# A change to a kernel

A Trainium2 kernel in raw Bass for eight cores. Each change is traced through the code before it is run; then its result is given, and at the end why.

## The inputs

The reference program's inputs, by name, type and shape, before any split over the cores:

~~~text
L0_attn_x: float32 [2, 8192, 1024]
L0_attn_Wq: float32 [1024, 1024]
L0_attn_bq: float32 [1024]
L0_attn_Wk: float32 [1024, 1024]
L0_attn_bk: float32 [1024]
L0_attn_We: float32 [16, 200, 20]
L0_attn_Wr: float32 [16, 200, 20]
L0_attn_Wc: float32 [40, 64]
L0_attn_bc: float32 [64]
L0_attn_Wo: float32 [1024, 1024]
L0_attn_bo: float32 [1024]
L0_ffn_w_gate: float32 [2816, 1024]
L0_ffn_w_up: float32 [2816, 1024]
L0_ffn_w_down: float32 [1024, 2816]
L1_attn_Wi: float32 [1024, 1024]
L1_attn_Wf: float32 [1024, 1024]
L1_attn_Wg: float32 [1024, 1024]
L1_attn_conv_i: float32 [1024, 4]
L1_attn_conv_f: float32 [1024, 4]
L1_attn_g_norm_weight: float32 [1024]
L1_attn_Wo: float32 [1024, 1024]
L1_ffn_We: float32 [8, 1024, 1024]
L1_ffn_be: float32 [8, 1024]
L1_ffn_Wg: float32 [1024, 8]
L1_ffn_bg: float32 [8]
~~~

## The kernel

This version passes the check below. Parts that the changes do not touch are left out, as marked.

~~~python
import numpy as np
import concourse.bass as bass
import concourse.mybir as mybir
from concourse.alu_op_type import AluOpType
from concourse.bass_utils import run_bass_kernel_spmd
F32 = mybir.dt.float32
BF16 = mybir.dt.bfloat16
F16 = mybir.dt.float16
I32 = mybir.dt.int32
AF = mybir.ActivationFunctionType
AX = mybir.AxisListType
ALU = AluOpType
D = 1024
KC = D // 128
H = 16
DKH = 64
LOWR = 20
LEN = 200
LEN2 = LEN - 128
IFF = 2816
ICH = IFF // 128
NEXP = 8
WARM = 128
SIXTH = float(np.float32(1.0 / 6.0) * np.float32(1.0 + 2.0 ** -22))
# ... lines 25 to 36 left out
def build_program(T_MAIN):
    TP = WARM + T_MAIN
    NT = TP // 128
    NTM = T_MAIN // 128
    GRA = _split(TP, 512)
    GRM = _split(T_MAIN, 512)
    NSL = _split(IFF, 512)
    nc = bass.Bass("TRN2", target_bir_lowering=False)
    pin = {}
    def din(name, shape):
        pin[name] = nc.dram_tensor(name, list(shape), F32, kind="ExternalInput").ap()
    din("xin", (TP, D)); din("xg", (LEN, D)); din("mwarm", (128, 1))
# ... lines 49 to 53 left out
    din("Wifg", (KC * 128, 3 * D)); din("Wo1", (128, KC * D))
    din("conv_i", (128, KC * 4)); din("conv_f", (128, KC * 4))
    din("gnw", (128, KC))
    din("WeE", (NEXP * 128, KC * D)); din("beE", (128, D))
    din("WgE", (128, KC * NEXP)); din("bgE", (1, NEXP))
    yout = nc.dram_tensor("y", [T_MAIN, D], F32, kind="ExternalOutput").ap()
    s_scr = nc.dram_tensor("s_scr", [TP, D], F32, kind="Internal").ap()
    wd_scr = nc.dram_tensor("wd_scr", [128, ICH * D], BF16, kind="Internal").ap()
# ... lines 62 to 67 stand in the diff
    def alloc(group, name, shape, dtype=F32):
        g = nc.sbuf_tensor(name, list(shape), dtype)
        groups.setdefault(group, []).append(g)
        return g.__enter__()
    def free_group(group):
        for g in reversed(groups.pop(group)):
            g.__exit__(None, None, None)
    sems = {}
    def sm(name):
        if name not in sems:
            sems[name] = nc.semaphore(name).__enter__()
        return sems[name]
    def wt(e, name, v):
        if v > 0:
            e.wait_ge(sm(name), v)
    pp = [nc.psum_tensor("pp%d" % i, [128, 512], F32).__enter__() for i in range(8)]
# ... lines 84 to 95 left out
    wg1_sb = alloc("AB", "wg1_sb", (128, KC * NEXP), BF16)
    R = 3
# ... lines 98 to 120 left out
    free_group("W1")
# ... lines 122 to 125 left out
    free_group("A2")
    free_group("A")
    HR = 3
# ... lines 129 to 134 left out
    xst = alloc("B", "xst", (128, D), BF16)
    xr = [alloc("B", "xr%d" % i, (128, D)) for i in range(2)]
    free_group("B")
    free_group("AB")
    NB = 2 * NTM + NEXP - 1
# ... lines 140 to 146 left out
    xn1T = alloc("D", "xn1T", (128, KC * TP), BF16)
    wim = [alloc("D", "wim%d" % i, (128, D), BF16) for i in range(3)]
# ... lines 149 to 151 left out
    be8 = alloc("D", "be8", (NEXP, D), BF16)
    ohb = alloc("D", "ohb", (NEXP, NB), BF16)
    tok_i = alloc("D", "tok_i", (128, NB), I32)
    alp_s = alloc("D", "alp_s", (128, NB))
    exp_i = alloc("D", "exp_i", (1, NB), I32)
# ... lines 157 to 161 left out
    rmsv = alloc("D", "rmsv", (128, NTM))
    yb = [xbuf2[:, 512 * i:512 * (i + 1)] for i in range(3)]
    xsT = xbuf2[:, 1536:2048].bitcast(BF16)
# ... lines 165 to 170 stand in the diff
    rev8 = alloc("E1", "rev8", (128, NEXP))
    thr = alloc("E1", "thr", (128, NTM))
    io_r = alloc("E1", "io_r", (128, 128))
    io_b = alloc("E1", "io_b", (128, NB))
# ... lines 175 to 199 left out
    ge7 = alloc("E1", "ge7", (128, NB * (NEXP - 1)))
    ex_f = alloc("E1", "ex_f", (128, NB))
    al12 = alloc("E1", "al12", (128, NC))
    al_h = alloc("E1", "al_h", (128, NC), BF16)
    al_l = alloc("E1", "al_l", (128, NC), BF16)
    a_all = alloc("E1", "a_all", (128, NC * 128), BF16)
    b_eq = alloc("E1", "b_eq", (128, NC * NB), BF16)
# ... lines 207 to 212 stand in the diff
    PARTS = [(g, w) for g in range(5) for w in range(3 if g > 0 else 2)]
    def block_after(m, g, w):
        p = PARTS.index((g, w))
        if EM0 <= m < EM0 + EMN and p > 0:
            return 13 * (m - EM0) + p - 1
        return None
    def by_dram(k):
        return k // 5 < EM0 + EMN
    def og_count(k, par):
        return sum(1 for j in range(par, k + 1, 3) if j % 5 > 0 and by_dram(j))
    HB = [(0, 1024), (1024, 1024), (2048, 768)]
    NPRE = 8
    GP = 2
# ... lines 226 to 228 left out
    units += [("X", 0, 0), ("X", 1, 0)]
    for t in range(NT):
        units.append(("H", t, 0))
        if t + 2 < NT:
            units.append(("X", t + 2, 0))
        units += [("H", t, 1), ("H", t, 2)]
    NU = len(units)
    at = {u: i for i, u in enumerate(units)}
    def width(i):
        kind, a, b = units[min(i, NU - 1)]
        return HB[b][1] if kind in ("H", "V") else D
# ... lines 240 to 248 left out
    def blocks(ap, c=128):
        return ap.rearrange("p (j c) -> p j c", c=c)
    def seg(j2, c, base, w):
        return blocks(j2[:, :], c)[:, :, base:base + w]
# ... lines 253 to 261 left out
    GRL = [(0, WARM)] + [(WARM + 512 * i, 512) for i in range(T_MAIN // 512)]
    def o_count(k):
        return 4 * (k // 5) + k % 5
    TB = [pp[6][:, :].bitcast(BF16), pp[7][:, :].bitcast(BF16)]
# ... lines 266 to 278 left out
    for t in range(NT):
# ... lines 280 to 286 left out
        if t + 2 < NT:
            jobs.append(("u", at[("X", t + 2, 0)]))
# ... lines 289 to 291 left out
    jn = {j: n for n, j in enumerate(jobs)}
# ... lines 293 to 297 left out
    def sp_program(e):
        e.dma_start(out=xbuf2[0:128, 0:D], in_=pin["xg"][0:128, :]).then_inc(sm("xg_ld"), 16)
        e.dma_start(out=xbuf2[0:LEN2, D:2 * D], in_=pin["xg"][128:LEN, :]).then_inc(sm("xg_ld"), 16)
        def unit_load(i):
            if i >= NU:
                return
            kind, a, b = units[i]
            if kind not in ("W", "V"):
                return
            if kind == "W":
                src = pin[("wg_nat", "wu_nat")[a]][128 * b:128 * (b + 1), :]
            else:
                src = pin["wd_nat"][128 * a:128 * (a + 1), HB[b][0]:HB[b][0] + HB[b][1]]
            wt(e, "u_round", i - R + 1)
            e.dma_start(out=ubuf[i % R][:, 0:width(i)], in_=src).then_inc(sm("w_ld%d" % (i % R)), 16)
        def v_store(i):
# ... lines 314 to 317 left out
            e.wait_ge(sm("tj_out"), jn[("u", i)] + 1)
            e.dma_start(out=blocks(wd_scr[:, :], D)[:, 8 * b:8 * b + n, 128 * a:128 * (a + 1)],
                        in_=blocks(vst[:, 0:128 * n])).then_inc(sm("vst_st"), 16)
        def x_load(n):
            t = n % NT
            e.dma_start(out=XB[n % 2], in_=pin["xin"][128 * t:128 * (t + 1), :]).then_inc(sm("x_ld%d" % (n % 2)), 16)
        for i in range(R):
            unit_load(i)
        e.dma_start(out=mwarm_sb[:], in_=pin["mwarm"][:]).then_inc(sm("mwarm_ld"), 16)
        e.dma_start(out=bc_sb[:], in_=pin["bc"][:]).then_inc(sm("bc_ld"), 16)
# ... lines 328 to 352 left out
        def s_load(t):
            e.dma_start(out=s_b[t % 2][:], in_=s_scr[128 * t:128 * (t + 1), :]).then_inc(sm("s_ld%d" % (t % 2)), 16)
            e.dma_start(out=xr[t % 2][:], in_=pin["xin"][128 * t:128 * (t + 1), :]).then_inc(sm("xr_ld%d" % (t % 2)), 16)
# ... lines 356 to 358 left out
        def xn1_store(t):
            e.wait_ge(sm("tj_out"), jn[("x1", t)] + 1)
            e.dma_start(out=blocks(xn1_scr[:, :], TP)[:, :, 128 * t:128 * (t + 1)],
                        in_=blocks(xst[:, :])).then_inc(sm("xn1_st"), 16)
# ... lines 363 to 369 left out
        for t in range(NT):
# ... lines 371 to 373 left out
            if t >= 4:
                xn1_store(t - 4)
            if t >= 3:
                xn1_rows(t - 3)
                e.wait_ge(sm("x1_st%d" % ((t - 3) % 2)), 16 * ((t - 3) // 2 + 1))
# ... lines 379 to 385 stand in the diff
        e.dma_start(out=gnw_sb[:], in_=pin["gnw"][:]).then_inc(sm("conv_ld"), 16)
        def xn1T_load(g):
            go, gn = GRL[g]
# ... lines 389 to 411 stand in the diff
            m, o = k // 5, T_MAIN * (k // 5) + GRL[k % 5][0] - WARM
            e.wait_ge(sm("o_full"), o_count(k))
            e.dma_start(out=oT_scr[:, o:o + 512], in_=slg[k % 3][:]).then_inc(sm("og_st%d" % (k % 3)), 16)
# ... lines 415 to 419 left out
        for m in range(EM0 + EMN):
            for g, w in PARTS:
                if w == 0:
                    og_store(5 * m + g - 2)
                b = block_after(m, g, w)
# ... lines 425 to 438 stand in the diff
            e.dma_start(out=XB[T % 2], in_=x1_scr[WARM + 128 * T:WARM + 128 * (T + 1), :]).then_inc(
                sm("xd_ld%d" % (T % 2)), 16)
            if T >= 2:
# ... lines 442 to 448 left out
    def act_program(e):
        def unit_cut(i):
            e.wait_ge(sm("u_norm"), i + 1)
            if i >= R:
                e.wait_ge(sm("tj_mm"), jn[("u", i - R)] + 1)
# ... lines 454 to 462 left out
        def x_norm(t):
            e.wait_ge(sm("ln0_b"), t + 1)
            if t > 0:
                e.wait_ge(sm("tj_mm"), jn[("xn", t - 1)] + 1)
            e.activation(out=xnbf[:], in_=XB[t % 2], func=AF.Identity, bias=ln_ab[:, 2 * t + 1:2 * t + 2],
                         scale=ln_ab[:, 2 * t:2 * t + 1]).then_inc(sm("xnbf_full"), 1)
        def out(job):
            n = jn[job]
            what, i = job
            src, w = TB[bank(n)], D
            e.wait_ge(sm("tj_mm"), n + 1)
# ... lines 474 to 477 left out
            if what == "xn":
                dst = blocks(xnT[i % 2][:, :])
            elif what == "q" or what == "k":
# ... lines 481 to 490 stand in the diff
                if kind == "W":
                    dst = seg((wgT, wuT)[a], IFF, 128 * b, 128)
                elif kind == "V":
                    v = v_no(i)
                    wt(e, "vst_st", 16 * v)
                    dst = blocks(vst[:, 0:w])
                elif kind == "X":
                    wt(e, "gu_mm", 6 * (a - 1))
                    dst = blocks(xqT[a % 2][:, :])
                else:
                    wt(e, "d_mm", 2 * (a - HR + 1))
                    dst = blocks(hqT[a % HR][:, HB[b][0]:HB[b][0] + w])
            e.activation(out=dst, in_=blocks(src[:, 0:w]), func=AF.Copy).then_inc(sm("tj_out"), 1)
        def q_square(t):
            for n in range(2):
                e.wait_ge(sm("q_mm"), 2 * t + n + 1)
                wt(e, "q_ss", t)
                e.activation(out=sq_t[:, 512 * n:512 * (n + 1)], in_=pp[n][:], func=AF.Square).then_inc(sm("q_sq"), 1)
        def k_square(t):
            for n in range(2):
                e.wait_ge(sm("k_mm"), 2 * t + n + 1)
                wt(e, "k_ss", t)
# ... lines 513 to 522 left out
        def s_out(t, n):
            e.wait_ge(sm("s_mm"), 2 * t + n + 1)
            wt(e, "s_st", 16 * t)
# ... lines 526 to 536 left out
        for half, blk in enumerate((ablk, bblk)):
            e.wait_ge(sm("fill"), 3)
            e.wait_ge(sm("ab_mm"), half + 1)
            for par in range(2):
                e.activation(out=blocks(blk[64 * par:64 * (par + 1), :])[:, :, 64 * par:64 * (par + 1)],
                             in_=blocks(pp[4 + half][64 * par:64 * (par + 1), :], DKH),
# ... lines 543 to 551 left out
        def head_root(t):
            e.wait_ge(sm("q_ss"), t + 1)
            e.wait_ge(sm("k_ss"), t + 1)
            wt(e, "kn_full", t)
# ... lines 556 to 591 left out
        def h_silu(t, s):
# ... lines 593 to 597 left out
            e.wait_ge(sm("gu_mm"), 6 * t + s + 1)
            e.activation(out=ubuf[i % R][:, c:c + n], in_=pp[2 * (s % GP)][:, 0:n], func=AF.Silu).then_inc(sm("h_silu"), 1)
        def unit_src(i):
            kind, a, b = units[i]
# ... lines 602 to 616 left out
        def ln1_norm(t):
            e.wait_ge(sm("ln1_b"), t + 1)
            if t > 0:
                e.wait_ge(sm("tj_mm"), jn[("x1", t - 1)] + 1)
# ... lines 621 to 692 left out
        def part_out(m, g, w):
# ... lines 694 to 703 left out
            e.wait_ge(sm(nm + "_mm"), k + 1)
# ... lines 705 to 722 left out
        def gates(k):
            gn = GRL[k % 5][1]
            e.wait_ge(sm("conv_i"), 3 * (k + 1))
            e.activation(out=ci[k % 3][:, 0:gn], in_=ci[k % 3][:, 0:gn], func=AF.Silu).then_inc(sm("i_silu"), 1)
            e.wait_ge(sm("conv_f"), 3 * (k + 1))
            e.activation(out=cf[k % 2][:, 0:gn], in_=cf[k % 2][:, 0:gn], func=AF.Sigmoid).then_inc(sm("f_sig"), 1)
# ... lines 729 to 734 left out
        def xs_out(b):
# ... lines 736 to 739 left out
            e.activation(out=xsT, in_=TB[1], func=AF.Copy).then_inc(sm("xsT_full"), 1)
# ... lines 741 to 772 left out
    def dve_program(e):
# ... lines 774 to 784 left out
        def inc(ins):
            ins.then_inc(sm("q_step"), 1)
            step[0] += 1
# ... lines 788 to 796 left out
        def ln_finish(p, slot, nm, i):
# ... lines 798 to 801 left out
            e.tensor_scalar(out=b, in0=mv[0:p, 0:1], scalar1=a, scalar2=-1.0, op0=ALU.mult,
                            op1=ALU.mult).then_inc(sm(nm + "_b"), 1)
            return a, b
        def unit_ready(i):
            kind, t, j = units[i]
# ... lines 807 to 811 left out
            else:
                for s in (2 * j, 2 * j + 1):
# ... lines 814 to 816 left out
                    e.tensor_tensor(out=part, in0=part, in1=pp[2 * (s % GP) + 1][:, 0:n],
                                    op=ALU.mult).then_inc(sm("h_mul"), 1)
                e.wait_ge(sm("h_mul"), 6 * t + 2 * j + 2)
            wt(e, "u_full", i - R + 1)
        def unit_step(i, norm=True, rounding=True):
            F, r = width(i), i % R
# ... lines 823 to 845 left out
            if norm:
                e.wait_ge(sm("q_step"), n0)
                e.tensor_tensor(out=blocks(ubuf[r][:, 0:F], 16), in0=blocks(ubuf[r][:, 0:F], 16),
                                in1=each16(uam[i % 2], nb), op=ALU.mult).then_inc(sm("u_norm"), 1)
# ... lines 850 to 854 left out
        for i, p in ((0, 128), (1, LEN2)):
# ... lines 856 to 860 left out
            e.tensor_scalar(out=(qn_bf, kn_bf)[i][0:p, :], in0=x, scalar1=a, scalar2=b,
                            op0=ALU.mult, op1=ALU.add).then_inc(sm("xng_full"), 1)
# ... lines 863 to 871 left out
        for t in range(NT):
# ... lines 873 to 887 left out
            for c, (nm, dst) in enumerate((("q", qn_bf), ("k", kn_bf))):
                if t > 0:
                    e.wait_ge(sm("tj_mm"), jn[(nm, t - 1)] + 1)
                for n in range(2):
                    ins = e.tensor_tensor(out=blocks(dst[:, 512 * n:512 * (n + 1)], DKH),
# ... lines 893 to 895 left out
                ins.then_inc(sm(nm + "n_full"), 1)
# ... lines 897 to 905 left out
        for i in range(NWA, NU):
            unit_step(i)
            kind, t, j = units[i]
# ... lines 909 to 921 left out
        def conv(m, g):
            k, (go, gn) = 5 * m + g, GRL[g]
            for tap in range(3):
                for raw, cb, csb, nm in ((rawi, ci, conv_i_sb, "i"), (rawf, cf, conv_f_sb, "f")):
# ... lines 926 to 934 left out
                    e.scalar_tensor_tensor(out=cb[k % ring][:, 0:gn], in0=raw[k % 2][:, tap:tap + gn],
                                           scalar=csb[:, 4 * m + tap:4 * m + tap + 1], in1=cb[k % ring][:, 0:gn],
                                           op0=ALU.mult, op1=ALU.add).then_inc(sm("conv_" + nm), 1)
# ... lines 938 to 940 left out
        def gate_scan(k):
            gn = GRL[k % 5][1]
            e.wait_ge(sm("i_silu"), k + 1)
            e.wait_ge(sm("f_sig"), k + 1)
            e.scalar_tensor_tensor(out=ci[k % 3][:, 0:gn], in0=cf[k % 2][:, 0:gn], scalar=-1.0,
                                   in1=ci[k % 3][:, 0:gn], op0=ALU.add, op1=ALU.mult).then_inc(sm("gate"), 1)
# ... lines 947 to 952 left out
            e.tensor_tensor_scan(out=ci[k % 3][:, 0:gn], data0=cf[k % 2][:, 0:gn], data1=ci[k % 3][:, 0:gn],
                                 initial=init, op0=ALU.mult, op1=ALU.add).then_inc(sm("scan"), 1)
            e.wait_ge(sm("scan"), k + 1)
            e.tensor_copy(out=hc[:, k % 2:k % 2 + 1], in_=ci[k % 3][:, gn - 1:gn]).then_inc(sm("hc"), 1)
        def gated(k):
# ... lines 958 to 961 left out
            if by_dram(k):
                dst = slg[k % 3][:]
            else:
                e.wait_ge(sm("e_mm"), 2 * NB)
                dst = oT[:, T_MAIN * m + o:T_MAIN * m + o + 512]
            e.scalar_tensor_tensor(out=dst, in0=ci[k % 3][:], scalar=ngnw[:, m:m + 1], in1=slg[k % 3][:],
                                   op0=ALU.mult, op1=ALU.mult).then_inc(sm("o_full"), 1)
# ... lines 969 to 979 left out
        inc(e.tensor_reduce(out=zm1[:], in_=zb(z_sb[:, :]), axis=AX.X, op=ALU.max))
        chk()
        for zs, zm, oh in ((z_sb, zm1, oh1), (z2, zm2, oh2)):
            inc(e.tensor_tensor(out=zb(w8[:, :]), in0=zb(zs[:, :]), in1=over(zm), op=ALU.is_ge))
            chk()
            inc(e.tensor_tensor(out=zb(w8[:, :]), in0=zb(w8[:, :]), in1=each_t(rev8), op=ALU.mult))
            chk()
            inc(e.tensor_reduce(out=first[:], in_=zb(w8[:, :]), axis=AX.X, op=ALU.max))
# ... lines 988 to 990 left out
            if oh is oh1:
                inc(e.scalar_tensor_tensor(out=z2[:], in0=oh1[:], scalar=-1e30, in1=z_sb[:], op0=ALU.mult,
                                           op1=ALU.add))
                chk()
                inc(e.tensor_reduce(out=zm2[:], in_=zb(z2[:, :]), axis=AX.X, op=ALU.max))
# ... lines 996 to 999 left out
        inc(e.tensor_tensor_scan(out=cum[:], data0=rmask[:], data1=pp[4][:, 128:256], initial=0.0, op0=ALU.mult,
                                 op1=ALU.add))
        chk()
        inc(e.tensor_tensor(out=more[:].rearrange("p (c t) -> p c t", t=NTM),
                            in0=cum[:].rearrange("p (c t) -> p c t", t=NTM)[:, :, NTM - 1:NTM].broadcast_to(
                                [128, NEXP, NTM]),
                            in1=thr[:, :].unsqueeze(1).broadcast_to([128, NEXP, NTM]), op=ALU.is_gt))
        inc(e.tensor_tensor(out=slot[:], in0=cum[:], in1=pp[4][:, 128:256], op=ALU.subtract))
        chk()
        inc(e.tensor_reduce(out=pc[:], in_=more[:].rearrange("p (c t) -> p c t", t=NTM), axis=AX.X, op=ALU.add))
        inc(e.tensor_tensor(out=slot[:], in0=slot[:], in1=pp[4][:, 0:128], op=ALU.add))
        chk()
        inc(e.tensor_tensor_scan(out=cinc[:], data0=one8[:], data1=pc[:], initial=0.0, op0=ALU.mult, op1=ALU.add))
        chk()
        inc(e.tensor_tensor(out=base[:], in0=cinc[:], in1=pc[:], op=ALU.subtract))
        inc(e.tensor_tensor(out=ge7[:].rearrange("p (b c) -> p b c", c=NEXP - 1),
                            in0=io_b[:, :].unsqueeze(2).broadcast_to([128, NB, NEXP - 1]),
                            in1=cinc[:, 0:NEXP - 1].unsqueeze(1).broadcast_to([128, NB, NEXP - 1]), op=ALU.is_ge))
        chk()
        inc(e.scalar_tensor_tensor(out=slot[:].rearrange("p (c t) -> p c t", t=NTM),
                                   in0=base[:, :].unsqueeze(2).broadcast_to([128, NEXP, NTM]), scalar=128.0,
# ... lines 1021 to 1027 stand in the diff
            inc(e.tensor_tensor(out=zb(w8[:, :]), in0=zb(oh[:, :]), in1=ze(slot[:, :]), op=ALU.mult))
            chk()
            inc(e.tensor_reduce(out=posf[:, NTM * c:NTM * (c + 1)], in_=zb(w8[:, :]), axis=AX.X, op=ALU.add))
            chk()
        inc(e.tensor_copy(out=pos_i[:], in_=posf[:]))
        chk()
        inc(e.tensor_scalar(out=blk_i[:], in0=pos_i[:], scalar1=7, scalar2=None, op0=ALU.logical_shift_right))
        inc(e.tensor_scalar(out=row_i[:], in0=pos_i[:], scalar1=127, scalar2=None, op0=ALU.bitwise_and))
        chk()
        inc(e.tensor_copy(out=blk_f[:], in_=blk_i[:]))
        inc(e.tensor_copy(out=row_f[:], in_=row_i[:]))
        e.wait_ge(sm("z_exp"), 1)
        inc(e.tensor_scalar(out=zm1[:], in0=zm2[:], scalar1=1.0, scalar2=None, op0=ALU.add))
        chk()
        inc(e.reciprocal(out=al12[:, 0:NTM], in_=zm1[:]))
        chk()
        inc(e.tensor_tensor(out=al12[:, NTM:NC], in0=al12[:, 0:NTM], in1=zm2[:], op=ALU.mult))
        chk()
        inc(e.tensor_copy(out=al_h[:], in_=al12[:]))
        chk()
        inc(e.tensor_tensor(out=al_l[:], in0=al12[:], in1=al_h[:], op=ALU.subtract))
        inc(e.tensor_tensor(out=blocks(a_all[:, :]), in0=io_r[:, :].unsqueeze(1).broadcast_to([128, NC, 128]),
                            in1=row_f[:, :].unsqueeze(2).broadcast_to([128, NC, 128]), op=ALU.is_equal))
        inc(e.tensor_tensor(out=blocks(b_eq[:, :], NB), in0=io_b[:, :].unsqueeze(1).broadcast_to([128, NC, NB]),
                            in1=blk_f[:, :].unsqueeze(2).broadcast_to([128, NC, NB]), op=ALU.is_equal))
        chk()
        b4 = blocks(b_all[:, :], 4 * NB)
        inc(e.tensor_scalar(out=b4[:, :, 0:NB], in0=blocks(b_eq[:, :], NB), scalar1=io_p[:, 0:1], scalar2=None,
                            op0=ALU.mult))
        for i, col in enumerate((io_t, al_h)):
            inc(e.tensor_tensor(out=b4[:, :, NB * (i + 1):NB * (i + 2)], in0=blocks(b_eq[:, :], NB),
                                in1=col[:, :].unsqueeze(2).broadcast_to([128, NC, NB]), op=ALU.mult))
        chk()
        e.tensor_tensor(out=b4[:, :, 3 * NB:4 * NB], in0=blocks(b_eq[:, :], NB),
                        in1=al_l[:, :].unsqueeze(2).broadcast_to([128, NC, NB]),
                        op=ALU.mult).then_inc(sm("rt_in"), 1)
        e.wait_ge(sm("conv_ld"), 48)
        inc(e.tensor_scalar(out=ngnw[:], in0=gnw_sb[:], scalar1=-1.0, scalar2=None, op0=ALU.mult))
        def row_tables():
            e.wait_ge(sm("rt_mm"), 2)
            inc(e.tensor_copy(out=tok4[:], in_=pp[5][:, 0:4 * NB]))
            chk()
            inc(e.scalar_tensor_tensor(out=tok4[:, 0:NB], in0=tok4[:, NB:2 * NB], scalar=128.0, in1=tok4[:, 0:NB],
                                       op0=ALU.mult, op1=ALU.add))
            chk()
            inc(e.tensor_scalar(out=tok_i[:], in0=tok4[:, 0:NB], scalar1=float(WARM), scalar2=None, op0=ALU.add))
            chk()
            e.tensor_tensor(out=alp_s[:], in0=tok4[:, 2 * NB:3 * NB], in1=tok4[:, 3 * NB:4 * NB],
                            op=ALU.add).then_inc(sm("rt_done"), 1)
# ... lines 1077 to 1086 left out
        e.tensor_scalar(out=rmsv[:], in0=pp[3][:, 0:NTM], scalar1=1.0 / D, scalar2=1e-5, op0=ALU.mult,
# ... lines 1088 to 1091 left out
        for T in range(NTM):
            e.wait_ge(sm("g1_full"), T + 1)
            for n in range(2):
                dst = acc[:, D * T + 512 * n:D * T + 512 * (n + 1)]
                e.wait_ge(sm("s1_mm"), 2 * T + n + 1)
                e.scalar_tensor_tensor(out=dst, in0=pp[4 + 2 * (T % 2) + n][:], scalar=rmsv[:, T:T + 1], in1=dst,
                                       op0=ALU.mult, op1=ALU.mult).then_inc(sm("y_mul"), 1)
    def pool_program(e):
# ... lines 1100 to 1103 left out
        for nm, row, col, w in (("bq", 0, 0, D), ("bk", 32, 0, D), ("bo", 64, 0, D), ("bgE", 0, D, NEXP)):
            e.dma_start(out=bias3[row:row + 1, col:col + w], in_=pin[nm][:]).then_inc(sm("bias_ld"), 16)
        for half, (dst, nm) in enumerate(((wel_sb, "WeL"), (wrl_sb, "WrL"))):
            e.dma_start(out=dst[0:128, 0:H * LOWR], in_=pin[nm][0:128, :]).then_inc(sm("wel_ld"), 16)
            e.dma_start(out=dst[0:LEN2, H * LOWR:2 * H * LOWR], in_=pin[nm][128:LEN, :]).then_inc(sm("wel_ld"), 16)
            e.dma_start(out=wc_sb[:, DKH * half:DKH * (half + 1)],
                        in_=pin["Wc"][LOWR * half:LOWR * (half + 1), :]).then_inc(sm("wel_ld"), 16)
        for dst, nm in ((wq_sb, "Wq"), (wk_sb, "Wk"), (wo_sb, "Wo0")):
            e.dma_start(out=dst[:], in_=pin[nm][:]).then_inc(sm(nm + "_ld"), 16)
        e.dma_start(out=wg1_sb[:], in_=pin["WgE"][:]).then_inc(sm("wg1_ld"), 16)
        def unit_scale(i):
            r, nb = i % R, width(i) // 16
            e.wait_ge(sm("u_round"), i + 1)
            out = blocks(ubig[r][:, 0:width(i)], 16)
            e.tensor_tensor(out=out, in0=out, in1=each16(usc[r], nb), op=ALU.mult).then_inc(sm("u_full"), 1)
        def x1_out(t):
            sb = s_b[t % 2]
            e.wait_ge(sm("g_full"), 2 * (t + 1))
            e.wait_ge(sm("s_ld%d" % (t % 2)), 16 * (t // 2 + 1))
            e.tensor_tensor(out=sb[:], in0=sb[:], in1=g_t[:], op=ALU.mult).then_inc(sm("x1_mul"), 1)
            e.wait_ge(sm("x1_mul"), t + 1)
            e.wait_ge(sm("xr_ld%d" % (t % 2)), 16 * (t // 2 + 1))
            e.tensor_tensor(out=sb[:], in0=sb[:], in1=xr[t % 2][:], op=ALU.add).then_inc(sm("x1_full"), 1)
# ... lines 1127 to 1151 stand in the diff
        e.iota(thr[:], [[128, NTM]], base=0, channel_multiplier=0,
               allow_small_or_imprecise_dtypes=True).then_inc(sm("rt_const"), 1)
        e.iota(io_r[:], [[1, 128]], base=0, channel_multiplier=0,
               allow_small_or_imprecise_dtypes=True).then_inc(sm("rt_const"), 1)
        e.iota(io_b[:], [[1, NB]], base=0, channel_multiplier=0,
# ... lines 1157 to 1163 left out
        e.memset(tri[:], 1.0).then_inc(sm("rt_one"), 1)
        e.memset(ones2[:], 1.0).then_inc(sm("rt_one"), 1)
        e.wait_ge(sm("rt_one"), 3)
# ... lines 1167 to 1181 stand in the diff
            wt(e, "xs_tr", b - 1)
# ... lines 1183 to 1198 stand in the diff
        def pair(T, c):
            if T >= NTM:
                return
# ... lines 1202 to 1206 left out
            e.indirect_dma_start(acc[:, D * T:D * (T + 1)], None, y_scr[:, :],
                                 bass.IndirectOffsetOnAxis(ap=pos_i[:, NTM * c + T:NTM * c + T + 1], axis=0),
                                 compute_op=(ALU.add if c == 1 else ALU.bypass)).then_inc(
                                     sm("y%d_ld%d" % (c + 1, T % 4)), 16)
        for T in range(4):
# ... lines 1212 to 1219 stand in the diff
        for T in range(NTM):
            at_ = acc[:, D * T:D * (T + 1)]
            e.wait_ge(sm("y_mul"), 2 * (T + 1))
            e.wait_ge(sm("xd_ld%d" % (T % 2)), 16 * (T // 2 + 1))
            e.tensor_tensor(out=at_, in0=at_, in1=XB[T % 2], op=ALU.add).then_inc(sm("y_full"), 1)
    def pe_program(e):
        def tr(job):
            n = jn[job]
            what, i = job
            b, w = bank(n), D
            wt(e, "tj_out", n - 1)
# ... lines 1231 to 1239 left out
            elif what == "z":
                e.wait_ge(sm("tj_out"), jn[("x1", i)] + 1)
                if i == 1:
                    e.wait_ge(sm("wg1_ld"), 16)
# ... lines 1244 to 1250 stand in the diff
            else:
                e.wait_ge(sm("u_full"), i + 1)
                src, w = ubig[i % R], width(i)
            for c in range(w // 128):
                ins = e.transpose(TB[b][:, 128 * c:128 * (c + 1)], src[:, 128 * c:128 * (c + 1)], ident[:])
            ins.then_inc(sm("tj_mm"), 1)
# ... lines 1257 to 1260 left out
        for half, src in enumerate((wel_sb, wrl_sb)):
            for h in range(H):
# ... lines 1263 to 1265 left out
                ins = e.matmul(out, src[0:LEN2, LOWR * (H + h):LOWR * (H + h + 1)],
                               kn_bf[0:LEN2, DKH * h:DKH * (h + 1)], start=False, stop=True)
                if h % 8 == 7:
                    ins.then_inc(sm("we_mm"), 1)
        for half in range(2):
            e.wait_ge(sm("wet_full"), 2 * half + 2)
            for h in range(H):
                par = h % 2
                ins = e.matmul(pp[4 + half][64 * par:64 * (par + 1), DKH * (h // 2):DKH * (h // 2 + 1)],
# ... lines 1275 to 1277 left out
            ins.then_inc(sm("ab_mm"), 1)
        def proj(out, bias, lhs, w, n, done):
            e.matmul(out[:], sel[:, 128 * bias:128 * (bias + 1)], bias3[:, 512 * n:512 * (n + 1)],
                     start=True, stop=False)
            for k in range(KC):
                ins = e.matmul(out[:], lhs[:, 128 * k:128 * (k + 1)], w[:, D * k + 512 * n:D * k + 512 * (n + 1)],
                               start=False, stop=(k == KC - 1))
            ins.then_inc(sm(done), 1)
        def qk(t):
            e.wait_ge(sm("tj_out"), jn[("xn", t)] + 1)
# ... lines 1288 to 1291 left out
            wt(e, "qn_full", t)
# ... lines 1293 to 1296 left out
            wt(e, "kn_full", t)
            for n in range(2):
                proj(pp[2 + n], 1, xnT[t % 2], wk_sb, n, "k_mm")
        def m(t, half):
            if half == 0:
                e.wait_ge(sm("tj_out"), jn[("k", t)] + 1)
            if t == 0:
                e.wait_ge(sm("ab_full"), 4)
            wt(e, "mT_full", 2 * t + half)
            for j in range(4):
# ... lines 1307 to 1310 left out
                ins = e.matmul(out, bblk[:, 128 * jj:128 * (jj + 1)], knT[t % 2][:, 128 * jj:128 * (jj + 1)],
                               start=False, stop=True)
            ins.then_inc(sm("m_mm"), 1)
        def s_proj(t, n):
# ... lines 1315 to 1317 left out
            wt(e, "s_full", 2 * t + n)
# ... lines 1319 to 1343 left out
        def gate_up(t, s):
# ... lines 1345 to 1349 left out
            if s == 0:
                e.wait_ge(sm("tj_out"), jn[("u", at[("X", t, 0)])] + 1)
            wt(e, "h_mul", g - 1)
            for k in range(KC):
# ... lines 1354 to 1356 left out
                ins = e.matmul(pp[2 * (s % GP) + 1][:, 0:n], lhs, wuT[:, IFF * k + o:IFF * k + o + n],
                               start=(k == 0), stop=(k == KC - 1))
            ins.then_inc(sm("gu_mm"), 1)
        def down(t, half):
# ... lines 1361 to 1363 left out
            if half == 0:
                e.wait_ge(sm("tj_out"), jn[("u", at[("H", t, 2)])] + 1)
                wt(e, "g_full", 2 * t)
            for k in range(11 * half, 11 * half + 11):
                for n in range(2):
                    ins = e.matmul(pp[4 + n][:], hqT[t % HR][:, 128 * k:128 * (k + 1)],
                                   wdT[:, D * k + 512 * n:D * k + 512 * (n + 1)],
                                   start=(k == 0), stop=(k == ICH - 1))
            ins.then_inc(sm("d_mm"), 1)
        def u_tr(kind, t, j):
            tr(("u", at[(kind, t, j)]))
        tr(("u", NWA - 2))
        tr(("u", NWA - 1))
        u_tr("X", 0, 0)
        for t in range(NT):
# ... lines 1379 to 1384 left out
            if t == 0:
                u_tr("X", 1, 0)
# ... lines 1387 to 1399 left out
            if t + 2 < NT:
                u_tr("X", t + 2, 0)
# ... lines 1402 to 1412 left out
        for t in (NT - 2, NT - 1):
            tr(("x1", t))
            tr(("z", t))
# ... lines 1416 to 1424 stand in the diff
            else:
# ... lines 1426 to 1432 stand in the diff
            if k % 5 == 0:
                return
            m, g = k // 5, k % 5
# ... lines 1436 to 1439 left out
            for i in range(4):
                T = 4 * (g - 1) + i
                ins = e.matmul(pp[3][:, T:T + 1], sqb[k % 2][:, 128 * i:128 * (i + 1)], onesb[:],
                               start=False, stop=(k == 5 * KC - 1 and i == 3))
            ins.then_inc(sm("rms_mm"), 1)
        def xs_tr(b):
            if b == NB:
                return
            e.wait_ge(sm("xs_ld%d" % (b % 2)), 16 * (b // 2 + 1))
            wt(e, "xsT_full", b)
            for c in range(KC):
                ins = e.transpose(TB[1][:, 128 * c:128 * (c + 1)], xs[b % 2][:, 128 * c:128 * (c + 1)], ident[:])
# ... lines 1452 to 1461 stand in the diff
                    wt(e, "y_ev", u - 2)
# ... lines 1463 to 1475 stand in the diff
                e.wait_ge(sm("rt_done"), 1)
                xs_tr(0)
            for g, w in PARTS:
# ... lines 1479 to 1490 left out
                if k == 1 and w == 2:
                    e.wait_ge(sm("rt_in"), 2)
                    for i in range(NC):
                        ins = e.matmul(pp[5][:, 0:4 * NB], a_all[:, 128 * i:128 * (i + 1)],
                                       b_all[:, 4 * NB * i:4 * NB * (i + 1)], start=(i == 0), stop=(i == NC - 1))
                    ins.then_inc(sm("rt_mm"), 1)
# ... lines 1497 to 1501 left out
        e.wait_ge(sm("oT_ld"), 16)
        e.wait_ge(sm("o_full"), 4 * KC)
        for T in range(NTM):
            for n in range(2):
                if T < 2:
                    e.wait_ge(sm("y_ev"), 2 * NB)
                else:
                    e.wait_ge(sm("y_mul"), 2 * (T - 2) + n + 1)
                for c in range(KC):
                    ins = e.matmul(pp[4 + 2 * (T % 2) + n][:],
                                   oT[:, T_MAIN * c + 128 * T:T_MAIN * c + 128 * (T + 1)],
                                   wo1[:, D * c + 512 * n:D * c + 512 * (n + 1)],
                                   start=(c == 0), stop=(c == KC - 1))
                ins.then_inc(sm("s1_mm"), 1)
# ... lines 1516 to 1522 left out
def _host_stage(inputs, T_MAIN, L):
    x = np.asarray(inputs["L0_attn_x"], dtype=np.float32)
    B = x.shape[0]
# ... lines 1526 to 1535 left out
    shared = {
# ... lines 1537 to 1542 left out
        "Wifg": np.ascontiguousarray(np.concatenate(
            [cols(f32["L1_attn_W" + c]) for c in "ifg"], axis=2).reshape(KC * 128, 3 * D)),
# ... lines 1545 to 1547 left out
        "WeE": np.concatenate([rows(w) for w in f32["L1_ffn_We"]], axis=0),
        "beE": np.tile(f32["L1_ffn_be"], (128 // NEXP, 1)),
# ... lines 1550 to 1568 left out
def kernel(**inputs):
    T_MAIN, L = 2048, 8192
# ... lines 1571 to 1576 left out
~~~

## The check

Each version is built for the chip and then run in the instruction-level simulator with its race detector on. The run must end, and the outputs must be finite and agree with the reference within bounds. A version can fail by a data race, a semaphore race, a deadlock, NaN or inf, wrong values, a read of memory that it has not written, or a refusal by the build. The simulator fills memory that was never written with NaN and refuses most reads of bytes that still belong to an earlier tile.

## Change 1, to the kernel above

~~~diff
--- before.py
+++ after.py
@@ -62,6 +62,8 @@
     xn1_scr = nc.dram_tensor("xn1_scr", [128, KC * TP], BF16, kind="Internal").ap()
     xn1r_scr = nc.dram_tensor("xn1r_scr", [TP, D], BF16, kind="Internal").ap()
     y_scr = nc.dram_tensor("y_scr", [(2 * NTM + NEXP - 1) * 128, D], F32, kind="Internal").ap()
+    wim_scr = nc.dram_tensor("wim_scr", [KC * 128, 3 * D], BF16, kind="Internal").ap()
+    weE_scr = nc.dram_tensor("weE_scr", [NEXP * 128, KC * D], BF16, kind="Internal").ap()
     oT_scr = nc.dram_tensor("oT_scr", [128, 6 * T_MAIN], BF16, kind="Internal").ap()
     x1_scr = nc.dram_tensor("x1_scr", [TP, D], F32, kind="Internal").ap()
     groups = {}
@@ -165,6 +167,7 @@
     oT = alloc("F", "oT", (128, KC * T_MAIN), BF16)
     acc = alloc("F", "acc", (128, NTM * D))
     wo1 = alloc("F", "wo1", (128, KC * D), BF16)
+    wimF = [alloc("F", "wimF%d" % i, (128, D), BF16) for i in range(3)]
     free_group("F")
     epad = alloc("E1", "epad", (128, 6 * KC * D), BF16)
     NC = 2 * NTM
@@ -207,6 +210,8 @@
     b_all = alloc("E1", "b_all", (128, NC * 4 * NB), BF16)
     tok4 = alloc("E1", "tok4", (128, 4 * NB))
     free_group("E1")
+    weEc = [alloc("E2", "weEc%d" % c, (128, NEXP * D), BF16) for c in range(KC)]
+    free_group("E2")
     weE8_at = (nc.sbuf_base + 31) // 32 * 32
     weE8 = alloc("D", "weE8", (128, NEXP * KC * D), BF16)
     EM0, EMN = 3, 3
@@ -379,7 +384,6 @@
                 s_load(t - 1)
             if t >= 2:
                 x1_store(t - 2)
-        xn1_store(NT - 4)
         e.wait_ge(sm("gu_mm"), 6 * NT)
         e.dma_start(out=conv_i_sb[:], in_=pin["conv_i"][:]).then_inc(sm("conv_ld"), 16)
         e.dma_start(out=conv_f_sb[:], in_=pin["conv_f"][:]).then_inc(sm("conv_ld"), 16)
@@ -389,23 +393,30 @@
             e.wait_ge(sm("xn1_st"), 16 * ((go + gn) // 128))
             e.dma_start(out=blocks(xn1T[:, :], TP)[:, :, go:go + gn],
                         in_=blocks(xn1_scr[:, :], TP)[:, :, go:go + gn]).then_inc(sm("xn1T_ld%d" % g), 16)
-        for g in range(4):
-            xn1T_load(g)
+        def wim_load(m, w):
+            nm = "ifg"[w]
+            wt(e, nm + "_mm", (5 if w < 2 else 4) * m)
+            e.dma_start(out=wim[w][:], in_=wim_scr[128 * m:128 * (m + 1), D * w:D * (w + 1)]).then_inc(
+                sm("wim_ld_" + nm), 16)
+        xn1T_load(0)
+        e.wait_ge(sm("wimc_st"), 16 * KC)
+        for w in range(3):
+            wim_load(0, w)
+        xn1T_load(1)
         xn1_rows(NT - 3)
-        xn1_store(NT - 3)
         e.wait_ge(sm("x1_st%d" % ((NT - 3) % 2)), 16 * ((NT - 3) // 2 + 1))
         s_load(NT - 1)
+        xn1T_load(2)
+        xn1T_load(3)
         for t in (NT - 2, NT - 1):
             x1_store(t)
             xn1_rows(t)
-            xn1_store(t)
-        e.wait_ge(sm("xn1_st"), 16 * NT)
+        e.wait_ge(sm("xn1_st"), 16 * (NT - 4))
         e.wait_ge(sm("xn1r_st"), 16 * NT)
         e.wait_ge(sm("mwarm_ld"), 16)
         e.wait_ge(sm("x1_st0"), 16 * ((NT + 1) // 2))
         e.wait_ge(sm("x1_st1"), 16 * (NT // 2))
         meet(e, 1)
-        xn1T_load(4)
         def og_store(k):
             if k < 0 or k % 5 == 0 or not by_dram(k):
                 return
@@ -425,14 +436,22 @@
                 if b is not None:
                     y_half(2 * b)
                     y_half(2 * b + 1)
+                if g == 4:
+                    wim_load(m + 1, w)
         for k in (5 * (EM0 + EMN) - 2, 5 * (EM0 + EMN) - 1):
             og_store(k)
         for i in range(3):
             e.wait_ge(sm("og_st%d" % i), 16 * og_count(5 * KC - 1, i))
             e.wait_ge(sm("y_wr%d" % i), 16 * ((2 * NB - i + 2) // 3))
         e.wait_ge(sm("e_mm"), 2 * NB)
+        for w in range(3):
+            e.dma_start(out=wimF[w][:], in_=wim_scr[128 * (KC - 1):128 * KC, D * w:D * (w + 1)]).then_inc(
+                sm("wimF_ld"), 16)
         w = T_MAIN * (EM0 + EMN)
-        e.dma_start(out=oT[:, 0:w], in_=oT_scr[:, :]).then_inc(sm("oT_ld"), 16)
+        e.dma_start(out=oT[:, 0:w], in_=oT_scr[:, 0:w]).then_inc(sm("oT_ld"), 16)
+        for m in range(EM0 + EMN, KC - 2):
+            for w in range(3):
+                wim_load(m + 1, w)
         for T in range(NTM):
             if T >= 2:
                 e.wait_ge(sm("y_full"), T - 1)
@@ -481,10 +500,14 @@
                 wt(e, "m_mm", 2 * (i - 1))
                 dst = blocks((qnT if what == "q" else knT)[i % 2][:, :])
             elif what == "x1":
-                wt(e, "xn1_st", 16 * i)
-                if i >= 2:
-                    e.wait_ge(sm("tj_mm"), jn[("z", i - 1)] + 1)
-                dst = blocks(xst[:, :])
+                if i + 4 >= NT:
+                    e.wait_ge(sm("gu_mm"), 6 * NT)
+                    dst = blocks(xn1T[:, :], TP)[:, :, 128 * i:128 * (i + 1)]
+                else:
+                    wt(e, "xn1_st", 16 * i)
+                    if i >= 2:
+                        e.wait_ge(sm("tj_mm"), jn[("z", i - 1)] + 1)
+                    dst = blocks(xst[:, :])
             else:
                 kind, a, b = units[i]
                 w = width(i)
@@ -1021,7 +1044,7 @@
                                    in1=slot[:].rearrange("p (c t) -> p c t", t=NTM), op0=ALU.mult, op1=ALU.add))
         inc(e.tensor_reduce(out=ex_f[:], in_=ge7[:].rearrange("p (b c) -> p b c", c=NEXP - 1), axis=AX.X, op=ALU.add))
         chk()
-        inc(e.tensor_scalar(out=exp_i[:], in0=ex_f[0:1, :], scalar1=float(KC * D), scalar2=None, op0=ALU.mult))
+        inc(e.tensor_scalar(out=exp_i[:], in0=ex_f[0:1, :], scalar1=float(D), scalar2=None, op0=ALU.mult))
         inc(e.tensor_scalar(out=ohb[:], in0=ex_f[0:NEXP, :], scalar1=io_p[0:NEXP, 0:1], scalar2=None,
                             op0=ALU.is_equal))
         for c, oh in enumerate((oh1, oh2)):
@@ -1127,25 +1150,21 @@
         for i in range(NU):
             kind, a, b = units[i]
             unit_scale(i)
+            if kind == "X" and 2 <= a < 2 + KC:
+                m = a - 2
+                e.dma_start(out=wim_scr[128 * m:128 * (m + 1), :],
+                            in_=pin["Wifg"][128 * m:128 * (m + 1), :]).then_inc(sm("wimc_st"), 16)
             if (kind == "X" and a >= 4) or (kind == "H" and b == 0 and a + 2 >= NT):
                 x1_out(a - 4 if kind == "X" else a - 2)
-        def wim_load(m, w):
-            nm = "ifg"[w]
-            if m > 0:
-                e.wait_ge(sm(nm + "_mm"), (5 if w < 2 else 4) * m)
-            e.dma_start(out=wim[w][:], in_=pin["Wifg"][128 * m:128 * (m + 1), D * w:D * (w + 1)]).then_inc(
-                sm("wim_ld_" + nm), 16)
-        def we_load(i):
-            e.dma_start(out=weE8[:, KC * D * i:KC * D * (i + 1)],
-                        in_=pin["WeE"][128 * i:128 * (i + 1), :]).then_inc(sm("weE_ld"), 16)
+        def we_load(i, c0, c1):
+            e.dma_start(out=weE8[:, :].rearrange("p (c e n) -> p c e n", e=NEXP, n=D)[:, c0:c1, i, :],
+                        in_=blocks(pin["WeE"][128 * i:128 * (i + 1), D * c0:D * c1], D)).then_inc(sm("weE_ld"), 16)
+        x1_out(NT - 2)
+        x1_out(NT - 1)
         e.wait_ge(sm("gu_mm"), 6 * NT)
-        for w in range(3):
-            wim_load(0, w)
         e.dma_start(out=be8[:], in_=pin["beE"][0:NEXP, :]).then_inc(sm("weE_ld"), 16)
-        x1_out(NT - 2)
-        we_load(0)
-        we_load(1)
-        x1_out(NT - 1)
+        we_load(0, 0, 6)
+        we_load(1, 0, 6)
         meet(e, 1)
         e.iota(rev8[:], [[-1, NEXP]], base=NEXP, channel_multiplier=0,
                allow_small_or_imprecise_dtypes=True).then_inc(sm("rt_const"), 1)
@@ -1167,15 +1186,11 @@
         e.memset(rmask[:].rearrange("p (c t) -> p c t", t=NTM)[:, :, 0:1], 0.0).then_inc(sm("rt_const"), 1)
         e.affine_select(out=tri[:], in_=tri[:], pattern=[[1, 128]], compare_op=ALU.is_gt, fill=0.0, base=0,
                         channel_multiplier=-1).then_inc(sm("rt_const"), 1)
-        WE = [(2, 3, 4), (5,), (6, 7), ()]
-        for m in range(EM0 + 1):
-            if m > 0:
-                for w in range(3):
-                    wim_load(m, w)
-            if m == EM0 - 1:
-                e.wait_ge(sm("rt_done"), 1)
-            for i in WE[m]:
-                we_load(i)
+        for i in range(2, NEXP):
+            we_load(i, 0, 6)
+        e.wait_ge(sm("rt_done"), 1)
+        for i in range(NEXP):
+            we_load(i, 6, KC)
         def gather(b):
             if b >= NB:
                 return
@@ -1183,16 +1198,8 @@
             e.indirect_dma_start(xs[b % 2][:], None, xn1r_scr[:, :],
                                  bass.IndirectOffsetOnAxis(ap=tok_i[:, b:b + 1], axis=0)).then_inc(
                                      sm("xs_ld%d" % (b % 2)), 16)
-        gather(0)
-        gather(1)
-        for m in range(EM0, EM0 + EMN):
-            for i in range(2, 13):
-                gather(13 * (m - EM0) + i)
-            wim_load(m + 1, 0)
-            wim_load(m + 1, 1)
-            gather(13 * (m - EM0 + 1))
-            gather(13 * (m - EM0 + 1) + 1)
-            wim_load(m + 1, 2)
+        for b in range(NB):
+            gather(b)
         e.wait_ge(sm("e_mm"), 2 * NB)
         for i in range(3):
             e.wait_ge(sm("y_wr%d" % i), 16 * ((2 * NB - i + 2) // 3))
@@ -1212,8 +1219,6 @@
             pair(T, 0)
         for T in range(NTM):
             if T == 6:
-                for w in range(3):
-                    wim_load(KC - 1, w)
                 e.dma_start(out=wo1[:], in_=pin["Wo1"][:]).then_inc(sm("wo1_ld"), 16)
             pair(T, 1)
             pair(T + 4, 0)
@@ -1244,7 +1249,8 @@
                 zo = pp[6 + b][:, 0:NEXP]
                 e.matmul(zo, sel[0:1, 0:128], bias3[0:1, D:D + NEXP], start=True, stop=False)
                 for c in range(KC):
-                    ins = e.matmul(zo, xst[:, 128 * c:128 * (c + 1)], wg1_sb[:, NEXP * c:NEXP * (c + 1)], start=False,
+                    x = xst[:, 128 * c:128 * (c + 1)] if i + 4 < NT else xn1T[:, TP * c + 128 * i:TP * c + 128 * (i + 1)]
+                    ins = e.matmul(zo, x, wg1_sb[:, NEXP * c:NEXP * (c + 1)], start=False,
                                    stop=(c == KC - 1))
                 ins.then_inc(sm("tj_mm"), 1)
                 return
@@ -1416,9 +1422,13 @@
         meet(e, 1)
         def l1_part(m, g, w):
             k, (go, gn), nm = 5 * m + g, GRL[g], "ifg"[w]
+            wm = wim[w] if m + 1 < KC else wimF[w]
             if g == 0 or (w == 2 and g == 1):
-                e.wait_ge(sm("wim_ld_" + nm), 16 * (m + 1))
-            if m == 0 and w == 0:
+                if m + 1 < KC:
+                    e.wait_ge(sm("wim_ld_" + nm), 16 * (m + 1))
+                else:
+                    e.wait_ge(sm("wimF_ld"), 16 * 3)
+            if m == 0 and w == 0 and g < 4:
                 e.wait_ge(sm("xn1T_ld%d" % g), 16)
             if w == 2:
                 wt(e, "slg_full", 4 * m + g - 1)
@@ -1426,7 +1436,7 @@
                 wt(e, nm + "_raw", k)
                 wt(e, nm + "_head", 4 * m + g)
             for c in range(KC):
-                ins = e.matmul(pp[w][:, 0:gn], wim[w][:, 128 * c:128 * (c + 1)],
+                ins = e.matmul(pp[w][:, 0:gn], wm[:, 128 * c:128 * (c + 1)],
                                xn1T[:, TP * c + go:TP * c + go + gn], start=(c == 0), stop=(c == KC - 1))
             ins.then_inc(sm(nm + "_mm"), 1)
         def rms_mm(k):
@@ -1452,10 +1462,10 @@
             ins.then_inc(sm("xs_tr"), 1)
         def expert_block(b):
             if b == 0:
-                e.wait_ge(sm("weE_ld"), 16 * (NEXP + 1))
+                e.wait_ge(sm("weE_ld"), 16 * (2 * NEXP + 1))
             with e.register() as reg:
                 e.reg_load(reg, exp_i[0:1, b:b + 1])
-                x = e.snap(reg, min_val=0, max_val=(NEXP - 1) * KC * D)
+                x = e.snap(reg, min_val=0, max_val=(NEXP - 1) * D)
                 e.wait_ge(sm("xsT_full"), b + 1)
                 for n in range(2):
                     u = 2 * b + n
@@ -1463,13 +1473,15 @@
                     out = pp[4 + u % 3][:]
                     e.matmul(out, ohb[:, b:b + 1].broadcast_to([NEXP, 128]), be8[:, 512 * n:512 * (n + 1)],
                              start=True, stop=False)
+                    o = x + 512 * n
                     for c in range(KC):
-                        o = x + (D * c + 512 * n)
-                        ins = e.matmul(out, xsT[:, 128 * c:128 * (c + 1)], weE8[:, bass.ds(o, 512)],
+                        ins = e.matmul(out, xsT[:, 128 * c:128 * (c + 1)], weEc[c][:, bass.ds(o, 512)],
                                        start=False, stop=(c == KC - 1))
-                        for v in ((o,) if c + n > 0 else ()) + (o * 2, o * 2 + weE8_at):
-                            e.free_register(e.to_reg(v))
+                        e.free_register(e.to_reg(o * 2 + (weE8_at + 2 * NEXP * D * c)))
                     ins.then_inc(sm("e_mm"), 1)
+                    e.free_register(e.to_reg(o * 2))
+                    if n == 1:
+                        e.free_register(e.to_reg(o))
                 e.free_register(e.to_reg(x))
         for m in range(KC):
             if m == EM0:
~~~

### Trace

1. The hunks, in order.
   - DRAM scratch `wim_scr` and `weE_scr` appear; nothing printed uses `weE_scr`.
   - `wimF` (3 x 2048 B) joins group F. `weEc`, eight tiles of 16384 B, forms group E2, freed before `weE8`.
   - SP: `xn1_store` for tiles 13 to 16 and `xn1T_load(4)` go; `wim_load` moves to SP; `wimF_ld` is new.
   - ACT: the `x1` output of tiles 13 to 16 goes straight into `xn1T`, after `gu_mm`.
   - DVE: `exp_i` is scaled by `D`.
   - Pool: cast copies into `wim_scr`, `we_load` by chunk range, both last `x1_out` calls moved up, plain gather loop.
   - PE: `z` reads `xn1T`, `l1_part` uses `wm`, `expert_block` reads `weEc`.

2. Constants: T_MAIN = 2048, TP = 2176, NT = 17, NTM = 16, NB = 39. `GRL` is (0,128), (128,512), (640,512), (1152,512), (1664,512).

3. `xn1_st` counts. The SP loop's `if t >= 4: xn1_store(t - 4)` stores tiles 0 to 12, so 13 stores. `xn1T_load` needs 16 times 1, 5, 9 and 13 for g = 0 to 3, the last being 208. The final wait `16 * (NT - 4)` is also 208. ACT's `wt(e, "xn1_st", 16 * i)` now runs only for i up to 12. Each store waits for an output that waited for the previous store, so increments do not mix. The counts agree.

4. Group 4 of `xn1T`. Tile 13 starts at column 1664, tile 16 ends at 2176: exactly `GRL[4]`. Both sides of the activation are [128, 8, 128]. Does PE read before the write lands? `l1_part` drops the wait for g = 4, but PE's tail runs `tr(("z", t))` for t = 16, which does `e.wait_ge(sm("tj_out"), jn[("x1", i)] + 1)`. `tj_out` is incremented on ACT outputs in job order, so that covers 13 to 15 too. The new `z` operand `xn1T[:, TP*c+128*i : ...]` is the same 128 columns. Closed.

5. Are those bytes free? `xn1T` is in D, over older groups. The earlier code already loaded groups 0 to 3 of every chunk, and `wim` just behind it, after `gu_mm` 102 and before the meeting. ACT takes the same wait. The newly early bytes are 1024 B gaps between ranges already proven writable at that point, and the last gap lies before `wim`.

6. Can ACT's `e.wait_ge(sm("gu_mm"), 6 * NT)` close a cycle? `gate_up(16,5)` has g = 101 and waits `h_mul` 100, so `h_silu(16,0..3)` must precede the output of tile 13 on ACT. The printed tail transposes tiles 15 and 16 after the loop; 13 and 14 come somewhere in lines 1379 to 1412. Evidence on how far gate-up runs ahead: the output of X(t+2) waits `gu_mm` 6*(t+1), so all of `gate_up(t)` is finished by that place in iteration t. Pool forms tile 13 at H(15,0) and 14 at H(16,0). Tile 14 can fit. For tile 13 everything hangs on whether its job stands after `h_silu(16,3)`. The job order (lines 280 to 291) and ACT's loop are left out, so no cycle can be shown; the risk stays open.

7. `wim` through DRAM. Pool issues copies at X units a = 2 to 9, m = 0 to 7: eight copies, each an F32 to BF16 cast. The Trainium skill's DMA page ties casts to the GpSimd queue, which is where they are. SP waits `wimc_st` 128, the full total, so shared increments do no harm. The SP loads are BF16 to BF16, legal there.

8. `wim_load` trips. `wim_load(0, w)` has zero waits on the part counters and follows `gu_mm`. At m = 0, g = 4, w = 0 SP waits `i_mm` 5: all five parts of m = 0. For w = 2 it waits `g_mm` 4. At m = 5 it loads m = 6. The extra loop `range(6, 6)` is empty. PE at m = 6 waits 112, the seventh load. At m = 7 PE takes `wimF` after `wimF_ld` 48, three loads of 16. Could SP be held in `y_half` while PE needs `wim`? At (m,4,0) the i load follows that block's halves; PE's next i part is after (m,4,2). The printed order shows no cycle.

9. `wimF` space: F grows to 32768 + 65536 + 16384 + 6144 = 120832 B, under the 131072 B of `weE8` at the same base. The bytes lie in chunk 7 of the experts. SP loads after `e_mm` 78, the end of all expert matmuls. Closed. `oT_scr[:, 0:w]` has w = 12288, the whole width.

10. Expert layout. `weE8` viewed as (c e n) puts chunk c, expert e at element 8192c + 1024e; `weEc[c]` starts at 16384c bytes and is indexed with 1024e. `exp_i` is e * D, and the largest slice is 7168 + 512 + 512 = 8192, in bounds. Loads: 8 + 8 + `be8` = 17, and PE waits `16 * (2 * NEXP + 1)` = 272. Every byte is written before its read.

11. Registers: the address freed is `o * 2 + (weE8_at + 16384 * c)`, per chunk; `o * 2` is freed per half and `o` only for n = 1, as `o` equals `x` for n = 0. Fewer are live at once than before.

12. E1 scratch: `epad` is 98304 B, equal to chunks 0 to 5. Loads of chunks 6 and 7 wait for `rt_done`, as experts 6 and 7 at the same bytes did. Closed.

13. Early expert loads. Experts 0 and 1 used to fill `weE8` bytes 0 to 32768 before the meeting; now they write 4096 B stripes every 16384 B, up to 86016. Do these hit live data such as `wdT`? The change puts `x1_out(NT - 1)` ahead of them, and that waits `g_full` 34, so the last `down` has finished and its operands are dead. Still live are `s_b`, `xr` and the tile-16 norm buffers. Addresses of most of group B are left out, so an overlap with them cannot be formed; `xr` is allocated last in B, well away from its start.

14. Does the moved `x1_out(16)` block anything? It needs `s_load(16)`, which SP issues after `xn1_rows(14)` and `x1_st0`. Those need tile 14's norm and store, not a Pool load. Pool's removed `wim_load` calls are not needed earlier than SP now supplies them.

15. Gathers: plain b = 0 to 38 with `wt(e, "xs_tr", b - 1)`, so each of the two `xs` slots is reused after its transposes. Pool has nothing else to serve in between, so no cycle appears.

16. Weighing. Counts, layouts, engine rules and orders close. The riskiest new access is the ACT write into `xn1T`, closed for memory by `gu_mm` 102 and for PE by the `z` wait. Two risks rest on unseen lines: a deadlock at tile 13's output, ahead of an early stripe meeting live B data. Neither is shown by the printed code, so the forecast is a pass with reserve.

Verdict before the run: it passes the check (chance of passing: 63 in 100).

### Result

The version read memory that it had not written, or went out of bounds.

~~~text
RuntimeError: Attempt to read data for sbuf tensor weEc0 (id: 149) accessed memory that's potentially conflicting with
  - weE8 (line 73, 
~~~

## Trying a fix

The message, cut after "line 73,", refuses a read of `weEc0` because its bytes count as data of `weE8`. Group E2 is freed before `weE8` is allocated, so `weEc[c]` and bytes 16384c onward of `weE8` are the same. The change has `we_load` still write through `weE8`, while `expert_block` now reads `weEc[c][:, bass.ds(o, 512)]`; step 10 checked bytes, not names. The allocation overlap alone is no fault: `oT` is also freed before `weE8`, yet is loaded and read under its own name in the passing kernel. Loads and reads need one name. Reading through `weE8` would also do, but would discard the offset shared by the chunks. Loading each `weEc[c]` keeps it. Loading whole chunks also returns the loads before the meeting to bytes 0 to 32768. `wimF` is loaded and read by its own name.

~~~diff
--- before.py
+++ after.py
@@ -1157,13 +1157,14 @@
             if (kind == "X" and a >= 4) or (kind == "H" and b == 0 and a + 2 >= NT):
                 x1_out(a - 4 if kind == "X" else a - 2)
-        def we_load(i, c0, c1):
-            e.dma_start(out=weE8[:, :].rearrange("p (c e n) -> p c e n", e=NEXP, n=D)[:, c0:c1, i, :],
-                        in_=blocks(pin["WeE"][128 * i:128 * (i + 1), D * c0:D * c1], D)).then_inc(sm("weE_ld"), 16)
+        def we_load(c):
+            e.dma_start(out=blocks(weEc[c][:, :], D),
+                        in_=pin["WeE"].rearrange("(e p) n -> p e n", p=128)[:, :, D * c:D * (c + 1)]).then_inc(
+                            sm("weE_ld"), 16)
         x1_out(NT - 2)
         x1_out(NT - 1)
         e.wait_ge(sm("gu_mm"), 6 * NT)
         e.dma_start(out=be8[:], in_=pin["beE"][0:NEXP, :]).then_inc(sm("weE_ld"), 16)
-        we_load(0, 0, 6)
-        we_load(1, 0, 6)
+        we_load(0)
+        we_load(1)
         meet(e, 1)
         e.iota(rev8[:], [[-1, NEXP]], base=NEXP, channel_multiplier=0,
@@ -1187,9 +1188,9 @@
         e.affine_select(out=tri[:], in_=tri[:], pattern=[[1, 128]], compare_op=ALU.is_gt, fill=0.0, base=0,
                         channel_multiplier=-1).then_inc(sm("rt_const"), 1)
-        for i in range(2, NEXP):
-            we_load(i, 0, 6)
+        for c in range(2, 6):
+            we_load(c)
         e.wait_ge(sm("rt_done"), 1)
-        for i in range(NEXP):
-            we_load(i, 6, KC)
+        for c in range(6, KC):
+            we_load(c)
         def gather(b):
             if b >= NB:
@@ -1463,5 +1464,5 @@
         def expert_block(b):
             if b == 0:
-                e.wait_ge(sm("weE_ld"), 16 * (2 * NEXP + 1))
+                e.wait_ge(sm("weE_ld"), 16 * (KC + 1))
             with e.register() as reg:
                 e.reg_load(reg, exp_i[0:1, b:b + 1])
~~~

Every `weEc[c]` is now written and read under one name. Eight chunk loads and `be8` give 9 increments of 16, the awaited 144. Each load carries eight experts of 1024 columns, matching `exp_i` scaled by `D`. Chunks 0 to 5 stay within `epad`; 6 and 7 still follow `rt_done`. No space is added. The new risk is the three-dimensional casting load; a fault hidden behind the refusal, such as a late race, weighs more. Chance of passing: 80 in 100.

The patched version passed the check.

The run confirms that loads and reads of the expert chunks under one name end the refusal; the patched version was not run on a chip. The patch removes the mismatch of names and so quiets the check. By the code the matmul would read the same expert bytes on a chip with or without it, so it mends no fault shown for the chip. It adds no order and keeps the offset shared by the chunks. It gives up loading expert by expert. The regrouped early loads were not tested alone, so the pass does not show they were needed. No printed line now accesses `weE8`; it only reserves the space.

## Why change 1 failed

The deciding rule comes from the message and the stated check: most reads of a tensor are refused where its bytes hold another tensor's data, even if the address and the data are the ones wanted. Before the change the matmul read `weE8[:, bass.ds(o, 512)]`, the name that the loads wrote.

By the code, the chip would get the right bytes in the failing version too: the loads stored each chunk and expert exactly where the matmul looks, and PE waits for the full `weE_ld` total. The objection shown is the checker's alone.

The trace in hindsight. Step 10 failed: "Every byte is written before its read" followed addresses and did not ask under which name. It took `weEc` as a second view of `weE8`, although step 1 had noted that E2 is freed before `weE8`. Step 16's "layouts ... close" inherits the error, and its "riskiest new access" should have been the `weEc` read.

Step 6's open deadlock question concerns the `gu_mm` wait before tile 13's output. The patched version keeps that wait and passed, so no deadlock appeared there. Step 13's worry about early stripes up to 86016 is gone from the patched version: chunks 0 and 1 fill the first 32768 B before the meeting, the range that experts 0 and 1 filled before the change. The failing run had all the stripes loaded before it stopped at the read of `weEc0`, and it reported no fault of theirs.

Step 11's "Fewer are live at once than before" does not hold for the peak: before and after, the printed frees leave at most `x`, `o`, `o * 2` and one address live. This played no part in the failure.

To carry over. When a change reads a buffer through a second tensor laid over the first, check that the bytes read were last written under the name used in the read. Matching addresses and a full semaphore count do not satisfy this checker.
